# A change to a kernel

A Trainium2 kernel in raw Bass. Each change is traced through the code before it is run; then its result is given, and at the end why.

## The inputs

The reference program's inputs, by name, type and shape:

~~~text
x: float32 [8, 512, 256]
cond_256: float32 [8, 64]
cond_64: float32 [8, 64]
L0_cond_input_basis: float32 [64, 256]
L0_cond_mode_to_rank: float32 [64, 64]
L0_cond_output_basis: float32 [64, 256]
L0_ffn_router_w: float32 [256, 8]
L0_ffn_w1: float32 [8, 256, 512]
L0_ffn_w2: float32 [8, 512, 256]
L1_cond_q_right: float32 [4, 64]
L1_cond_spectral_gate: float32 [1, 1, 1, 64]
L1_ffn_wqkv: float32 [2, 256, 1536]
L1_ffn_q_scale: float32 [2, 64]
L1_ffn_k_scale: float32 [2, 64]
L1_ffn_wo: float32 [2, 512, 256]
L1_ffn_ln_g: float32 [2, 256]
L1_ffn_ln_b: float32 [2, 256]
L1_ffn_w1: float32 [2, 256, 1364]
L1_ffn_b1: float32 [2, 1364]
L1_ffn_w2: float32 [2, 682, 256]
L1_ffn_b2: float32 [2, 256]
~~~

## The kernel

This version passes the check below. Parts that the changes do not touch are left out, as marked.

~~~python
from contextlib import ExitStack
import concourse.bass as bass
from concourse import mybir
from concourse.alu_op_type import AluOpType as ALU
import numpy as np
F32 = mybir.dt.float32
BF16 = mybir.dt.bfloat16
U32 = mybir.dt.uint32
ACT = mybir.ActivationFunctionType
AX = mybir.AxisListType
P = 128
B, T, D = 8, 512, 256
DC = D // P
NW = T // P
K = 64
E, F = 8, 512
FC = F // P
TOP = 2
G = TOP * NW
TILES = TOP * B * T // P + E
PAIRS = TILES // 2
CH = B * NW
MW = K + E
N_MADE = 19
L = 2
H, DH = 8, 64
INNER = H * DH
IC = INNER // P
HID = D * 4 * 2 // 3
HJ = [P] * ((HID - P // 2) // P) + [(HID - P // 2) % P, P // 2]
NJ = len(HJ)
AT = [sum(HJ[:j]) for j in range(NJ)]
FULL = NJ - 2
GATE_AT = [HID + HJ[-1] + AT[j] for j in range(NJ - 1)] + [HID]
MASKED = -1.0e30
LN_EPS = 1e-5
NORM_FLOOR = 1e-24
LN_SHIFT = 2.0 ** 20
class Counter:
    def __init__(self, start=None):
        self.n = dict(start or {})
    def take(self, name, k):
        v = self.n.get(name, 0)
        self.n[name] = v + k
        return v
def window_start(s, l, w):
    return [dict(kind=kind, s=s, l=l, w=w) for kind in ("qkv", "rope", "square_sum", "norm", "turn")]
ORDERS = [line.split() for line in """
# ... lines 49 to 52 left out
""".strip().split("\n")]
def attention_steps(s, l, after, before=None):
    out = []
    for w in range(NW):
        following = window_start(s, l, w + 1) if w + 1 < NW else window_start(*after, 0) if after else []
        following = {x["kind"]: x for x in following}
        for name in ORDERS[w]:
# ... lines 60 to 65 left out
            if name.endswith("'"):
                at_ = (s, l, w - 1) if w else before and (*before, NW - 1)
            if at_:
                out.append(dict(kind=kind, s=at_[0], l=at_[1], w=at_[2], **(dict(g=int(g)) if g else {})))
    if after is None:
        for name in ORDERS[0]:
            if name.endswith("'"):
# ... lines 73 to 75 left out
def ffn_steps(s, l):
    def st(kind, **kw):
        return dict(kind=kind, s=s, l=l, **kw)
    out = [st("wo", c=c) for c in range(DC)] + [st("mean"), st("var"), st("hnorm")]
    out += [st("gate", j=j) for j in range(NJ)] + [st("gelu")]
    out += [st("value", j=j) for j in range(NJ - 1)] + [st("down", c=c) for c in range(DC)]
    return out
def load_steps(s):
    return [dict(kind="load", s=s), dict(kind="rotate", s=s)]
def pick_steps(s):
    return [dict(kind="pick", s=s, k=k) for k in range(TOP)]
def out_steps(s):
    return [dict(kind="out", s=s)]
FFN_AT = [4, 8, 12, 17, 17, 20, 20, 23, 26, 26, 28, 28, 33, 33, 33, 33, 35, 41, 49]
TAIL_AT = [18, 47, 60]
LOAD_AT = [8, 17, 26, 40]
VECTOR_LATER = dict(down=-2, fin=-3, hnorm=-2, mean=-2, out=-3, rr=1, score=-1, square_sum=-1, turn_p=-1, value=-1, var=-3, wo=-1)
SCALAR_LATER = dict(gate=1, gelu=6, load=1, mean=2, qkv=3, score=4, turn=1, var=3)
def own_order(steps, later):
    at = sorted(range(len(steps)), key=lambda n: (n + later.get(steps[n]["kind"], 0), n))
    return [steps[n] for n in at]
def place(attention, other, where):
    out, j = [], 0
    upto = before_next(attention)
    for i, x in enumerate(attention):
        while j < len(other) and min(where[j], upto) <= i:
            out.append(other[j])
            j += 1
        out.append(x)
    return out + other[j:]
def before_next(attention):
    found = [i for i, x in enumerate(attention) if x["kind"] == "qkv" and x["w"] == 0]
    return found[-1] if found else len(attention)
def head_of(g, hh):
    return 4 * (g // 2) + g % 2 + 2 * hh
USES = dict(qkv=3, turn=2, turn_r=1, wo=1, mean=1, var=1, gate=1, value=1, down=1, load=DC, rotate=DC, out=NW)
# ... lines 112 to 141 left out
    def section(att, after, before, other, where):
        return place(attention_steps(*att, after, before), other, where)
# ... lines 144 to 148 left out
    def front(picks):
        return (section((1, 0), (0, 1), (0, 0), ffn_steps(0, 0), ffn_at)
                + section((0, 1), (1, 1), (1, 0), picks + ffn_steps(1, 0), [0] * len(picks) + ffn_at))
# ... lines 152 to 161 left out
def build(nc, x, cond_256, cond_64, L0_cond_input_basis, L0_cond_mode_to_rank, L0_cond_output_basis,
# ... lines 163 to 166 left out
    NP = 3
    USE, WIN, GRP, FFN, OUTS = per["use"], per["win_qkv"], per["grp_pv"], per["ffn"], per["outs"]
    LOADS = per["load"]
    assert per["pick"] == LOADS
    assert USE % NP == 0 and WIN % 4 == 0 and GRP % 4 == 0
    ITER = B // 2
    hid_d = nc.dram_tensor("hid_rows", [P * CH, K], F32, kind="Internal").ap()
    w1p_d = nc.dram_tensor("w1_folded", [E * K, F], F32, kind="Internal").ap()
    slots_y = nc.dram_tensor("slots_y", [TILES * P, D], F32, kind="Internal").ap()
    SY = slots_y.rearrange("(u a p) d -> u p a d", p=P, a=2)
    x1 = nc.dram_tensor("x_after_moe", [B, P, NW, D], F32, kind="Internal").ap()
    with ExitStack() as whole:
        def scope(stack):
            return (lambda name, shape, dt=F32: stack.enter_context(nc.sbuf_tensor(name, shape, dt)),
                    lambda name, shape, dt=F32: stack.enter_context(nc.psum_tensor(name, shape, dt)),
                    lambda name: stack.enter_context(nc.semaphore(name)))
        sb, _, sem = scope(whole)
        ident = sb("ident", [P, P])
        mean_w = sb("mean_w", [P, P])
        ident_bf = sb("ident_bf", [P, P], BF16)
# ... lines 187 to 205 left out
        loaded = sem("loaded")
        small_b = sem("small_b")
        XROW = x.rearrange("b (w p) d -> b p w d", p=P)
        experts = ExitStack()
        sb_e = lambda name, shape, dt=F32: experts.enter_context(nc.sbuf_tensor(name, shape, dt))
        w1m = sb_e("w1m", [P, E, DC, F])
        w2m = sb_e("w2m", [P, E, FC, D])
        tile_w1 = sb_e("tile_w1", [1, TILES], U32)
        idx = sb_e("idx", [P, TILES], U32)
        tile_expert = sb_e("tile_expert", [1, TILES], U32)
        with ExitStack() as st:
            sb, ps, sem = scope(st)
            rw = sb("rw", [P, DC, E])
            basis = sb("basis", [K, D])
            basisT = sb("basisT", [P, DC, K])
            raw = sb("raw", [K, K])
            rawT = sb("rawT", [K, K])
            outb = sb("outb", [K, D])
            outbT = sb("outbT", [P, DC, K])
            c256 = sb("c256", [P, B])
            c64 = sb("c64", [K, B])
            aug = sb("aug", [K, 2 * K])
            row = sb("row", [K, 2 * K])
            below = sb("below", [K, K])
            small = sb("small", [K, 16])
            UT = sb("UT", [K, K])
            mtrT = sb("mtrT", [K, K])
            prod = sb("prod", [K, K])
            srow = sb("srow", [K, 1])
            cs = sb("cs", [K, B])
            base = sb("base", [K, MW])
            qr = sb("qr", [P, 4])
            nql = sb("nql", [P, 4])
            nqr = sb("nqr", [P, 4])
            ql = sb("ql", [P, 4])
            gate = sb("gate", [P, 1])
            ss = sb("ss", [P, 8])
            sq8 = sb("sq8", [P, 2, B])
            Lm = sb("Lm", [P, 4, 4])
            Rm = sb("Rm", [P, 4, 4])
            coef = sb("coef", [P, 4, 4])
            cterm = sb("cterm", [P, 4, 4])
            rtab = sb("rtab", [P, 4, NW, DH])
            sc = sb("sc", [P, L, 4, DH])
# ... lines 250 to 262 left out
            earlier = sb("earlier", [P, P], BF16)
# ... lines 264 to 267 left out
            sizes = [2 * B // 2 * MW, B // 2 * MW], [CH * E, CH * E] + [CH] * 6 + [B * G] * 3 + [TILES]
            starts = [[sum(of[:k]) for k in range(len(of))] for of in sizes]
            parts = [[late[i][:, a:a + n_] for a, n_ in zip(starts[i], sizes[i])] for i in range(2)]
            Z = parts[0][0][0:K, :].rearrange("p (a j n) -> p a j n", a=2, n=MW)
            M = parts[0][1].rearrange("p (j n) -> p j n", n=MW)
# ... lines 273 to 300 left out
            pb = ps("pb", [P, 512])
            rk = ps("rk", [P, 512])
            lnb_b = xb[:, 0, :]
            turn_bank = [tb, [xb[:, 2, :], xb[:, 3, :]]]
            proj_bank = [pb, xb[:, 1, :]]
            tok_bank = [xb[:, b, :] for b in range(4)] + [tb[0], tb[1], pb, rk]
            basis_in = sem("basis_in")
            small_in = sem("small_in")
            small_late = sem("small_late")
            made = sem("made")
            pe_prep = sem("pe_prep")
            v_prep = sem("v_prep")
            p_prep = sem("p_prep")
            a_prep = sem("a_prep")
            x_in = [sem(f"x_in{i}") for i in range(3)]
            x_full = sem("x_full")
            x_copied = sem("x_copied")
            proj_full = sem("proj_full_r")
            projT_done = sem("projT_done")
            w1p_full = sem("w1p_full")
            w1p_copied = sem("w1p_copied")
            w1p_stored = [sem(f"w1p_stored{i}") for i in range(4)]
            lnb_full = sem("lnb_full")
            UT_full = sem("UT_full")
            UT_copied = sem("UT_copied")
            mtr_full = sem("mtr_full")
            mtr_copied = sem("mtr_copied")
            z_ready = sem("z_ready")
            m_full = sem("m_full")
            m_ready = sem("m_ready")
            tok_full = sem("tok_full")
            lg_taken = sem("lg_taken")
            hid_taken = sem("hid_taken")
            hid_stored = sem("hid_stored")
            hits_ready = sem("hits_ready")
            gap_done = sem("gap_done")
            exp_done = sem("exp_done_a")
            totals_full = sem("totals_full")
            totals_ready = sem("totals_ready")
            count_full = sem("count_full")
            spread_ready = sem("spread_ready")
            rank_full = sem("rank_full")
            hot_ready = sem("hot_ready")
            hot_used = sem("hot_used")
            chunk_copied = sem("chunk_copied")
            N_SMALL = 8
            N_LATE = 16
            PREP_QN = 5
            N_POOL = 28
            ROUND = 1.5 * 2.0 ** 23
            with nc.Block() as block:
                @block.sync
                def _(sp):
                    n = [0, 0]
                    def small_load(dst, src, what=small_in):
                        sp.dma_start(dst, src, allow_slow_non_contiguous=True).then_inc(what, 16)
                        n[what is small_late] += 1
                    def load_x(b):
                        sp.dma_start(xin[b % 3][:, :, :], XROW[b]).then_inc(x_in[b % 3], 16)
                    sp.dma_start(raw[:, :], L0_cond_mode_to_rank).then_inc(basis_in, 16)
                    sp.dma_start(basis[:, :], L0_cond_input_basis).then_inc(basis_in, 16)
                    sp.dma_start(outb[:, :], L0_cond_output_basis).then_inc(basis_in, 16)
                    for b in range(3):
                        load_x(b)
                    for half in range(2):
                        small_load(c256[half * K:(half + 1) * K, :], cond_256.rearrange("b k -> k b"))
                        small_load(qr[half * K:(half + 1) * K, :], L1_cond_q_right.rearrange("q k -> k q"))
                        small_load(gate[half * K:(half + 1) * K, :],
                                   L1_cond_spectral_gate.rearrange("a b c k -> k (a b c)"))
                    small_load(c64[:, :], cond_64.rearrange("b k -> k b"))
                    small_load(rw[:, :, :], L0_ffn_router_w.rearrange("(c p) e -> p c e", p=P))
                    def load_w1(e):
                        sp.dma_start(w1m[:, e, :, :], L0_ffn_w1[e].rearrange("(c p) f -> p c f", p=P)
                                     ).then_inc(expert_w1, 16)
# ... lines 375 to 391 left out
                    small_load(b2[:, :, :], L1_ffn_b2.rearrange("l (c p) -> p l c", p=P), small_late)
                    assert n == [N_SMALL, N_LATE], n
                    for e in range(E):
                        sp.dma_start(w2m[:, e, :, :], L0_ffn_w2[e].rearrange("(c p) d -> p c d", p=P)
                                     ).then_inc(expert_w2, 16)
                    for l in range(L):
                        src = L1_ffn_w1[l].rearrange("(c p) n -> p c n", p=P)
                        for to, at_, n_ in ((0, 0, HID), (HID, HID + AT[-1], HJ[-1]), (HID + HJ[-1], HID, AT[-1])):
                            sp.dma_start(w1[:, l, :, to:to + n_], src[:, :, at_:at_ + n_]).then_inc(layer_weights, 16)
                    for l in range(L):
                        sp.dma_start(wqkv[:, l, :, :], L1_ffn_wqkv[l].rearrange("(c p) n -> p c n", p=P)
# ... lines 403 to 417 left out
                def _(pool):
                    pool.memset(ident[:, :], 0.0).then_inc(made, 1)
                    pool.memset(ones[:, :], 1.0).then_inc(made, 1)
                    pool.memset(below[:, :], 0.0).then_inc(made, 1)
                    pool.memset(mask[:, :, :], 0.0).then_inc(made, 1)
                    pool.memset(earlier[:, :], 1.0).then_inc(made, 1)
# ... lines 424 to 446 left out
                    def pool_step(ins):
                        n[0] += 1
                        ins.then_inc(p_prep, 1)
                        pool.wait_ge(p_prep, n[0])
# ... lines 451 to 463 left out
                    QN = n[0]
# ... lines 465 to 473 left out
                    W_, X_, Y_, Z_ = 0, 1, 2, 3
# ... lines 475 to 509 left out
                    pool_step(pool.tensor_copy(offset[:, :], off_i[:, :]))
                    assert n[0] == N_POOL, n[0]
                    pool.wait_ge(small_late, 16 * N_LATE)
                    for l in range(L):
                        for kind in range(4):
                            last = pool.tensor_tensor(tabs[:, l, kind, :, :], rtab[:, kind, :, :],
                                                   sc[:, l, kind, :].unsqueeze(1).to_broadcast([P, NW, DH]), ALU.mult)
                @block.tensor
                def _(pe):
# ... lines 519 to 521 left out
                    def done(mm):
                        n[0] += 1
                        mm.then_inc(pe_prep, 1)
                    done(pe.matmul(rk[0:K, 0:K], raw[:, :], raw[:, :], start=True, stop=True))
                    done(pe.transpose(pb[0:K, 0:K], raw[:, :], ident[0:K, 0:K]))
                    for c in range(DC):
                        pe.transpose(tb[0][:, c * K:(c + 1) * K], outb[:, c * P:(c + 1) * P], ident[0:K, 0:K])
                    for c in range(DC):
                        mm = pe.transpose(tb[1][:, c * K:(c + 1) * K], basis[:, c * P:(c + 1) * P], ident[0:K, 0:K])
                    done(mm)
                    assert n[0] == 3
                    def turn_x(b, c):
                        pe.wait_ge(x_in[b % 3], 16 * (b // 3) + 16)
                        if b >= 2:
                            pe.wait_ge(x_copied, DC * (b - 2) + c + 1)
                        for w in range(NW):
                            mm = pe.transpose(turn_bank[b % 2][c][:, w * P:(w + 1) * P],
                                              xin[b % 3][:, w, c * P:(c + 1) * P], ident[:, :])
                        mm.then_inc(x_full, 1)
                    def proj(b, c):
                        if c == 0:
                            pe.wait_ge(x_copied, DC * b + DC)
                            if b >= 2:
                                pe.wait_ge(projT_done, b - 1)
                        half = slice(b % 2 * K, b % 2 * K + K)
                        mm = pe.matmul(proj_bank[b % 2][half, :], basisT[:, c, :], xT[b % 2][:, c, :],
                                       start=(c == 0), stop=(c == DC - 1))
                        if c == DC - 1:
                            mm.then_inc(proj_full, 1)
                    def fold(e, c):
                        if c == 0:
                            pe.wait_ge(expert_w1, 16 * E)
                            pe.wait_ge(projT_done, B)
                            if e >= 2:
                                pe.wait_ge(w1p_copied, e - 1)
                        mm = pe.matmul(proj_bank[e % 2][0:K, :], outbT[:, c, :], w1m[:, e, c, :],
                                       start=(c == 0), stop=(c == DC - 1))
                        if c == DC - 1:
                            mm.then_inc(w1p_full, 1)
                    def router_product():
                        for c in range(DC):
                            mm = pe.matmul(lnb_b[0:K, K:K + E], outbT[:, c, :], rw[:, c, :],
                                           start=(c == 0), stop=(c == DC - 1))
                        mm.then_inc(lnb_full, 1)
                    beside = [(turn_x, 0, 0), (turn_x, 0, 1)]
                    for b in range(B):
                        if b + 1 < B:
                            beside += [(turn_x, b + 1, 0), (turn_x, b + 1, 1)]
                        beside += [(proj, b, 0), (proj, b, 1)]
                    beside += [(fold, e, c) for e in range(E) for c in range(DC)]
                    for k in range(K):
                        pe.wait_ge(v_prep, 3 + 3 * k)
                        pe.matmul(rk[0:K, k:K + k + 1], ident[0:K, k:k + 1].to_broadcast([K, K]), aug[:, k:K + k + 1],
                                  start=True, stop=True).then_inc(pe_prep, 1)
                        if k >= 4 and beside:
                            do, which, c = beside.pop(0)
                            do(which, c)
                    assert not beside
                    pe.wait_ge(small_in, 16 * N_SMALL)
                    router_product()
                    base_v = 3 + 3 * K
                    pe.wait_ge(v_prep, base_v)
                    pe.transpose(rk[0:K, 0:K], aug[:, K:2 * K], ident[0:K, 0:K]).then_inc(UT_full, 1)
                    pe.wait_ge(UT_copied, 1)
                    pe.wait_ge(w1p_copied, E)
                    pe.matmul(pb[0:K, 0:K], UT[:, :], rawT[:, :], start=True, stop=True).then_inc(mtr_full, 1)
                    pe.wait_ge(z_ready, 1)
                    for par in range(2):
                        mm = pe.matmul(xb[par * K:(par + 1) * K, 0, 0:B // 2 * MW], mtrT[:, :],
                                       Z[:, par, :, :].rearrange("p j n -> p (j n)"), start=True, stop=True)
                    mm.then_inc(m_full, 1)
                    pe.wait_ge(m_ready, 1)
                    for j in range(B // 2):
                        for w in range(NW):
                            for par in range(2):
                                half = slice(par * K, par * K + K)
                                mm = pe.matmul(tok_bank[2 * j + par][:, w * MW:(w + 1) * MW],
                                               projT[half, j, w * P:(w + 1) * P], M[half, j, :], start=True, stop=True)
                                if w == NW - 1:
                                    mm.then_inc(tok_full, 1)
                    all_hits = hits[:, :, :, :, :].rearrange("p b k w e -> p (b k w) e")
                    pe.wait_ge(hits_ready, 1)
                    pe.wait_ge(hid_taken, 3)
                    for e in range(E):
                        mm = pe.matmul(xb[0:K, 1, e:e + 1], all_hits[:, :, e], ones_bf[:, 0:1], start=True, stop=True)
                    mm.then_inc(totals_full, 1)
                    ranks = xb[:, 0, :]
                    pe.matmul(ranks, earlier[:, :], all_hits.rearrange("p g e -> p (g e)"), start=True, stop=False)
                    pe.wait_ge(totals_ready, 1)
                    pe.matmul(xb[:, 1, 2 * E:3 * E], ones_bf[0:K, :], totals[:, :], start=True, stop=True
                              ).then_inc(count_full, 1)
                    pe.wait_ge(spread_ready, 1)
                    pe.matmul(ranks, ones_bf[0:K, :], spread[:, :, :].rearrange("p g e -> p (g e)"),
                              start=False, stop=True).then_inc(rank_full, 1)
                    for b in range(B):
                        pe.wait_ge(hot_ready, b + 1)
                        for g in range(G):
                            mm = pe.matmul(xb[:, 2, 0:2 * TILES], hot_row[b % 2][:, :, g],
                                           hot_id[b % 2][:, :, :, g].rearrange("p a t -> p (a t)"),
                                           start=(b == 0 and g == 0), stop=(b == B - 1 and g == G - 1))
                        mm.then_inc(hot_used, 1)
                @block.vector
                def _(v):
                    n = [0]
                    def step(ins):
                        n[0] += 1
                        ins.then_inc(v_prep, 1)
                        v.wait_ge(v_prep, n[0])
                    v.wait_ge(made, N_MADE)
                    v.wait_ge(pe_prep, 3)
                    v.tensor_copy(rawT[:, :], pb[0:K, 0:K])
                    v.tensor_copy(basisT[:, :, :], tb[1][:, 0:DC * K].rearrange("p (c k) -> p c k", c=DC))
                    v.tensor_copy(outbT[:, :, :], tb[0][:, 0:DC * K].rearrange("p (c k) -> p c k", c=DC))
                    v.tensor_copy(aug[:, K:2 * K], ident[0:K, 0:K])
                    step(v.tensor_scalar(prod[:, :], ident[0:K, 0:K], 1e-4, None, ALU.mult))
                    step(v.tensor_tensor(aug[:, 0:K], rk[0:K, 0:K], prod[:, :], ALU.add))
                    v.tensor_copy(base[:, 0:K], ident[0:K, 0:K])
                    step(v.memset(small[:, :], 0.0))
                    for k in range(K):
                        step(v.tensor_scalar(small[:, 1:2], aug[:, k:k + 1], below[:, k:k + 1], None, ALU.mult))
                        live = slice(k, K + k + 1)
                        v.wait_ge(pe_prep, 3 + k + 1)
                        v.reciprocal(small[:, 0:1], rk[0:K, k:k + 1])
                        step(v.tensor_scalar(row[:, live], rk[0:K, live], small[:, 1:2], None, ALU.mult))
                        step(v.scalar_tensor_tensor(aug[:, live], row[:, live], small[:, 0:1], aug[:, live],
                                                    ALU.mult, ALU.add))
                    step(v.tensor_tensor(row[:, 0:K], aug[:, 0:K], ident[0:K, 0:K], ALU.mult))
                    step(v.tensor_reduce(small[:, 2:3], row[:, 0:K], AX.X, ALU.add))
                    v.wait_ge(UT_full, 1)
                    v.tensor_copy(UT[:, :], rk[0:K, 0:K]).then_inc(UT_copied, 1)
                    v.wait_ge(lnb_full, 1)
                    v.tensor_copy(base[:, K:MW], lnb_b[0:K, K:K + E])
                    v.wait_ge(a_prep, 4)
                    step(v.tensor_scalar(small[:, 5:6], small[:, 4:5], small[:, 4:5], small[:, 2:3],
                                         ALU.mult, ALU.mult))
                    step(v.tensor_scalar(small[:, 6:7], small[:, 5:6], -0.5, 1.5, ALU.mult, ALU.add))
                    v.wait_ge(mtr_full, 1)
                    step(v.tensor_tensor(prod[:, :], pb[0:K, 0:K], rawT[:, :], ALU.mult))
                    v.tensor_copy(mtrT[:, :], pb[0:K, 0:K])
                    step(v.tensor_reduce(small[:, 9:10], prod[:, :], AX.X, ALU.add))
                    step(v.tensor_scalar(small[:, 7:8], small[:, 9:10], 0.0, 2.0, ALU.is_ge, ALU.mult))
                    step(v.tensor_scalar(small[:, 8:9], small[:, 7:8], -1.0, small[:, 6:7], ALU.add, ALU.mult))
                    step(v.tensor_scalar(srow[:, :], small[:, 8:9], small[:, 4:5], None, ALU.mult))
                    step(v.tensor_scalar(cs[:, :], c64[:, :], srow[:, 0:1], None, ALU.mult))
                    for par in range(2):
                        last = v.tensor_tensor(Z[:, par, :, :],
                                               base[:, :].unsqueeze(1).to_broadcast([K, B // 2, MW]),
                                               cs[:, par:B:2].unsqueeze(2).to_broadcast([K, B // 2, MW]), ALU.mult)
                    last.then_inc(z_ready, 1)
                    v.wait_ge(m_full, 1)
                    for par in range(2):
                        half = slice(par * K, par * K + K)
                        last = v.tensor_tensor(M[half, :, :],
                                               xb[half, 0, 0:B // 2 * MW].rearrange("p (j n) -> p j n", j=B // 2),
                                               c256[half, par:B:2].unsqueeze(2).to_broadcast([K, B // 2, MW]), ALU.mult)
                    last.then_inc(m_ready, 1)
                    for b in range(B):
# ... lines 679 to 685 left out
                    def best(of, k, biggest):
                        step(v.tensor_reduce(biggest[:, :], of[:, :, :], AX.X, ALU.max))
                        step(v.tensor_tensor(top[:, :, :], of[:, :, :], biggest[:, :].unsqueeze(2).to_broadcast(by_chunk),
                                             ALU.is_equal))
                        step(v.tensor_tensor(top[:, :, :], top[:, :, :], rev[:, :].unsqueeze(1).to_broadcast(by_chunk),
                                             ALU.mult))
                        step(v.tensor_reduce(first_of[:, :], top[:, :, :], AX.X, ALU.max))
                        return v.tensor_tensor(
                            hits[:, :, k, :, :], top[:, :, :].rearrange("p (b w) e -> p b w e", b=B),
                            first_of[:, :].rearrange("p (b w) -> p b w", b=B).unsqueeze(3).to_broadcast([P, B, NW, E]),
                            ALU.is_equal)
                    step(best(lg, 0, m1))
# ... lines 698 to 700 left out
                    best(lg, 1, m2).then_inc(hits_ready, 1)
                    v.tensor_tensor(gap[:, :], m2[:, :], m1[:, :], ALU.subtract).then_inc(gap_done, 1)
                    v.wait_ge(totals_full, 1)
                    v.tensor_copy(totals[:, :], xb[0:K, 1, 0:E]).then_inc(totals_ready, 1)
                    v.wait_ge(totals_ready, 1)
                    v.tensor_tensor(spread[:, :, :], earlier[0:K, 0:K].unsqueeze(2).to_broadcast([K, K, E]),
                                    totals[:, :].unsqueeze(1).to_broadcast([K, K, E]), ALU.mult).then_inc(spread_ready, 1)
                    v.wait_ge(count_full, 1)
                    step(v.tensor_copy(count[:, :], xb[:, 1, 2 * E:3 * E]))
                    step(v.tensor_tensor(over[:, :, :], count[:, :].unsqueeze(2).to_broadcast([P, E, CH]),
                                         limit[:, :].unsqueeze(1).to_broadcast([P, E, CH]), ALU.is_gt))
                    step(v.tensor_reduce(tiles[:, :], over[:, :, :], AX.X, ALU.add))
                    step(v.tensor_tensor(behind[:, :, :], below_e[:, :, :],
                                         tiles[:, :].unsqueeze(1).to_broadcast([P, E, E]), ALU.mult))
# ... lines 715 to 729 left out
                    for b in range(B):
# ... lines 731 to 736 left out
                        step(v.tensor_tensor(hot_tile[:, :, :], iota_r[:, 0:TILES, :],
                                             tile_bf[:, b, :].unsqueeze(1).to_broadcast([P, TILES, 8]), ALU.is_equal))
                        v.tensor_scalar(hot_id[b % 2][:, 0, :, :], hot_tile[:, :, :], part[:, 0:1], None, ALU.mult)
                        v.tensor_tensor(
                            hot_id[b % 2][:, 1, :, :], hot_tile[:, :, :],
                            chunk[:, b, :, :].rearrange("p k w -> p (k w)").unsqueeze(1).to_broadcast([P, TILES, 8]),
                            ALU.mult).then_inc(hot_ready, 1)
                    tt_ = [1, TILES, E]
                    step(v.tensor_tensor(tile_a[:, :, :], offset[0:1, :].unsqueeze(2).to_broadcast(tt_),
                                         begin[0:1, :].unsqueeze(1).to_broadcast(tt_), ALU.is_ge))
                    step(v.tensor_reduce(tile_f[:, :], tile_a[:, :, :], AX.X, ALU.add))
                    v.tensor_scalar(tile_expert[:, :], tile_f[:, :], -1.0, None, ALU.add)
                    v.tensor_scalar(tile_w1[:, :], tile_f[:, :], -1.0, float(K), ALU.add, ALU.mult)
                    v.wait_ge(chunk_copied, 1)
# ... lines 751 to 753 left out
                    step(v.tensor_scalar(den[:, :], eg[:, :], 1.0, 2.0, ALU.add, ALU.mult))
                    step(v.reciprocal(den[:, :], den[:, :]))
                    wk = wts[:, :, :].rearrange("p b (k w) -> p b k w", k=TOP)
                    dn = den[:, :].rearrange("p (b w) -> p b w", b=B)
# ... lines 758 to 760 left out
                def _(a):
                    for l in range(L):
                        for side in range(2):
                            f = side * HID
                            a.dma_start(b1raw[:, l, side, 0:FULL],
                                        L1_ffn_b1[l, f:f + FULL * P].rearrange("(j p) -> p j", p=P),
                                        allow_slow_non_contiguous=True).then_inc(small_b, 16)
                            for j in range(FULL, NJ):
                                a.dma_start(b1raw[0:HJ[j], l, side, j:j + 1],
                                            L1_ffn_b1[l, f + AT[j]:f + AT[j] + HJ[j]].rearrange("(p o) -> p o", o=1),
                                            allow_slow_non_contiguous=True).then_inc(small_b, 16)
                    a.preload_act_table_set("natural_log_exp_and_others")
                    def copy_x(b, c):
                        a.wait_ge(x_full, b * DC + c + 1)
                        if b >= 2:
                            a.wait_ge(proj_full, b - 1)
                        a.copy(xT[b % 2][:, c, :], turn_bank[b % 2][c][:, :]).then_inc(x_copied, 1)
                    def copy_proj(b):
                        half = slice(b % 2 * K, b % 2 * K + K)
                        a.wait_ge(proj_full, b + 1)
                        a.copy(projT[half, b // 2, :], proj_bank[b % 2][half, :]).then_inc(projT_done, 1)
                    for c in range(DC):
                        copy_x(0, c)
                    for b in range(B):
                        if b + 1 < B:
                            for c in range(DC):
                                copy_x(b + 1, c)
                        copy_proj(b)
                        if b == 2:
                            a.wait_ge(p_prep, PREP_QN)
                            a.activation(ss[:, 2:4], ss[:, 0:2], ACT.Ln).then_inc(a_prep, 1)
                            a.wait_ge(a_prep, 1)
                            a.activation(ss[:, 2:4], ss[:, 2:4], ACT.Exp, scale=-0.5).then_inc(a_prep, 1)
                    for e in range(E):
                        a.wait_ge(w1p_full, e + 1)
                        if e >= 4:
                            a.wait_ge(w1p_stored[e % 4], 16 * (e // 4))
                        a.copy(w1p[e % 4], proj_bank[e % 2][0:K, :]).then_inc(w1p_copied, 1)
                        a.wait_ge(w1p_copied, e + 1)
                        a.dma_start(w1p_d[e * K:(e + 1) * K, :], w1p[e % 4]).then_inc(w1p_stored[e % 4], 16)
                    base_v = 3 + 3 * K
                    a.wait_ge(v_prep, base_v + 2)
                    a.activation(small[:, 3:4], small[:, 2:3], ACT.Ln).then_inc(a_prep, 1)
                    a.wait_ge(a_prep, 3)
                    a.activation(small[:, 4:5], small[:, 3:4], ACT.Exp, scale=-0.5).then_inc(a_prep, 1)
                    for b in range(B):
                        a.wait_ge(lg_taken, b + 1)
                        a.copy(hidtok[:, b * NW:(b + 1) * NW, :],
                               tok_bank[b][:, 0:NW * MW].rearrange("p (w n) -> p w n", w=NW)[:, :, 0:K]
                               ).then_inc(hid_taken, 1)
                    a.wait_ge(gap_done, 1)
                    a.activation(eg[:, :], gap[:, :], ACT.Exp).then_inc(exp_done, 1)
                    a.wait_ge(hot_used, B)
                    a.copy(chunk_sum[:, :], xb[:, 2, TILES:2 * TILES]).then_inc(chunk_copied, 1)
        with ExitStack() as st:
            sb, ps, sem = scope(st)
            NB = 6
            hx = [sb(f"hx{i}", [P, 2, K]) for i in range(NB)]
            w1x = [sb(f"w1x{i}", [P, F]) for i in range(NB)]
            xs = [sb(f"xs{i}", [P, P]) for i in range(2)]
            tanh = [sb(f"tanh{i}", [P, FC, P]) for i in range(2)]
            hT = [sb(f"hT{i}", [P, 2, FC, P]) for i in range(2)]
            yt = [sb(f"yt{i}", [P, 2, D]) for i in range(NB)]
# ... lines 824 to 837 left out
            def wait_done(eng, s, value):
                if not (isinstance(value, int) and value <= 0):
                    eng.wait_ge(s, value)
            def pairs_walk(eng, one):
                with eng.Fori(0, PAIRS // NB - 1) as i:
                    for k in range(NB):
                        one(i * NB + k, k, i, PAIRS)
                for k in range(NB):
                    one(PAIRS - NB + k, k, PAIRS // NB - 1, NB - k)
            with nc.Block() as block:
                @block.sync
                def _(sp):
                    def fetch(u, k):
                        for par in range(2):
                            row_ = sp.value_load(tile_w1[0:1, bass.ds(u * 2 + par, 1)], min_val=0, max_val=(E - 1) * K)
                            sp.dma_start(w1x[k][par * K:(par + 1) * K, :], w1p_d[bass.ds(row_, K), :]).then_inc(w1_in[k], 16)
# ... lines 854 to 856 left out
                    def one(u, k, i, left):
                        sp.wait_ge(y_copied, u * 2 + 3)
                        sp.dma_start(SY[u], yt[k][:, :, :]).then_inc(y_stored[k], 16)
                        if left > NB:
                            fetch(u + NB, k)
# ... lines 862 to 865 left out
                def _(pool):
                    for u in range(PAIRS):
                        if u >= NB:
                            pool.wait_ge(x_full, u - NB + 1)
                        for par in range(2):
                            t = 2 * u + par
                            pool.indirect_dma_start(
                                out=hx[u % NB][:, par, :], out_offset=None, in_=hid_d,
                                in_offset=bass.IndirectOffsetOnAxis(ap=idx[:, t:t + 1], axis=0)
                            ).then_inc(pair_in[u % NB], 16)
                @block.tensor
                def _(pe):
                    def turn_x(u, k, n):
                        pe.wait_ge(pair_in[k], n * 32 + 32)
                        wait_done(pe, xs_done, u)
                        pe.transpose(xb[:, :], hx[k][:, :, :].rearrange("p a r -> p (a r)"), ident[:, :]).then_inc(x_full, 1)
                    def up(u, k, n):
                        pe.wait_ge(w1_in[k % NB], n * 32 + 32)
                        pe.wait_ge(xs_done, u + 1)
                        for j in range(FC):
                            for par in range(2):
                                half = slice(par * K, par * K + K)
                                mm = pe.matmul(ub[k % 2][par][:, j, :], w1x[k % NB][half, j * P:(j + 1) * P],
                                               xs[k % 2][half, :], start=True, stop=True)
                        mm.then_inc(u_full, 1)
                    def down(u, k):
                        for par in range(2):
                            e = pe.value_load(tile_expert[0:1, bass.ds(u * 2 + par, 1)], min_val=0, max_val=E - 1)
                            pe.wait_ge(h_done, u * 2 + (par + 1))
                            if par == 0:
                                pe.wait_ge(y_copied, u * 2 + 1)
                            for j in range(FC):
                                mm = pe.matmul(yb[par][:, 0:D], hT[k % 2][:, par, j, :],
                                               w2m[:, bass.ds(e, 1), j, :].rearrange("p o d -> p (o d)"),
                                               start=(j == 0), stop=(j == FC - 1))
                            mm.then_inc(y_full, 1)
                    def one(u, k, i, left):
                        if left > 2:
                            turn_x(u + 2, (k + 2) % NB, i + (k + 2) // NB)
                        if left > 1:
                            up(u + 1, k + 1, i + (k + 1) // NB)
                        down(u, k)
# ... lines 908 to 917 left out
                    def silu(u, k):
                        for par in range(2):
                            v.wait_ge(tanh_done, u * 2 + (par + 1))
                            v.scalar_tensor_tensor(hT[k % 2][:, par, :, :], tanh[par][:, :, :], 1.0, ub[k % 2][par][:, :, :],
                                                   ALU.add, ALU.mult).then_inc(h_done, 1)
                    def one(u, k, i, left):
                        if left > 1:
                            silu(u + 1, k + 1)
                        v.wait_ge(y_full, u * 2 + 2)
                        v.wait_ge(y_stored[k], i * 16 + 16)
                        v.tensor_copy(yt[k][:, 1, :], yb[1][:, 0:D]).then_inc(y_copied, 1)
# ... lines 929 to 933 left out
                    def copy_x(u, k):
                        a.wait_ge(x_full, u + 1)
                        a.copy(xs[k % 2][:, :], xb[:, :]).then_inc(xs_done, 1)
                    def act(u, k):
                        a.wait_ge(u_full, u + 1)
                        for par in range(2):
                            wait_done(a, h_done, u * 2 + (par - 1))
                            a.activation(tanh[par][:, :, :], ub[k % 2][par][:, :, :], ACT.Tanh, scale=0.5
                                         ).then_inc(tanh_done, 1)
                    def one(u, k, i, left):
                        if left > 2:
                            copy_x(u + 2, k + 2)
                        if left > 1:
                            act(u + 1, k + 1)
                        a.wait_ge(y_full, u * 2 + 1)
                        a.wait_ge(y_stored[k], i * 16 + 16)
                        a.copy(yt[k][:, 0, :], yb[0][:, 0:D]).then_inc(y_copied, 1)
# ... lines 951 to 955 left out
        with ExitStack() as st:
# ... lines 957 to 1032 left out
            def at(count, i, per_body, mul=1, add=0):
                return i * (per_body * mul) + (count * mul + add)
            def wait(eng, s, value):
                if not (isinstance(value, int) and value <= 0):
                    eng.wait_ge(s, value)
            def wait_taken(eng, u, i):
                eng.wait_ge(proj_taken[u % NP], at(u // NP, i, USE // NP, 1, 1))
            def wait_full(eng, u, i):
                eng.wait_ge(proj_full, at(u, i, USE, 1, 1))
                return pj[u % NP]
            def xs(s, c, t0=0, n=T):
                return xT[s][:, c, 1 - c + t0:1 - c + t0 + n]
            def walk(eng, one, later):
                for st in own_order(first, later):
                    one(st, 0)
                with eng.Fori(0, ITER - 1) as i:
                    for st in own_order(body, later):
                        one(st, i)
                for st in own_order(last, later):
                    one(st, ITER - 1)
            def move_p(eng, copy, st, i):
                g = st["grp"]
                n = 2 if st["w"] else 1
                eng.wait_ge(pt_full, at(g, i, GRP, 1, 1))
                wait(eng, pv_done, at(g, i, GRP, 1, -3))
                copy(pT[:, g % 4, :, 0:n, :], pt[g % 2][:, :, 0:n, :]).then_inc(pt_taken[g % 2], 1)
            with nc.Block() as block:
                @block.sync
                def _(sp):
                    def fetch(n):
                        sp.dma_start(x1tok[:, :, :], XROW[n]).then_inc(loaded, 16)
                    def fetch_again(n):
                        sp.dma_start(x1out[:, :, :], x1[n]).then_inc(reloaded, 16)
# ... lines 1066 to 1094 left out
                def _(pe):
# ... lines 1096 to 1105 left out
                    def bank(u, i):
                        wait(pe, proj_taken[u % NP], at(u // NP, i, USE // NP))
                        return pj[u % NP]
                    def one(st, i):
# ... lines 1110 to 1203 left out
                        elif kind == "mean":
                            pe.wait_ge(xsum_ready, at(st["ffn"], i, FFN, 1, 1))
                            o = bank(u, i)
                            pe.matmul(o[:, :], mean_w[:, :], xsq[:, 0, :], start=True, stop=True).then_inc(proj_full, 1)
                        elif kind == "var":
                            pe.wait_ge(var_in, at(st["ffn"], i, FFN, 1, 1))
                            o = bank(u, i)
                            pe.matmul(o[:, :], mean_w[:, :], xsq[:, 0, :], start=True, stop=True).then_inc(proj_full, 1)
                        elif kind in ("gate", "value"):
                            j = st["j"]
# ... lines 1214 to 1353 left out
                def _(v):
# ... lines 1355 to 1362 left out
                    def one(st, i):
# ... lines 1364 to 1392 left out
                        elif kind == "square_sum":
# ... lines 1394 to 1399 left out
                            v.wait_ge(summed, at(win, i, WIN, 1, 1))
                            v.tensor_scalar(ss[:, :], ss[:, :], NORM_FLOOR, None, ALU.max).then_inc(floored, 1)
                        elif kind == "norm":
                            win = st["win"]
                            v.wait_ge(added, at(win, i, WIN, 1, 1))
                            v.wait_ge(norm_ready, at(win, i, WIN, 1, 1))
                            v.tensor_tensor(
                                roped[:, :, :].rearrange("p k (h d) -> p (k h) d", h=H),
                                direct[:, :, :].rearrange("p k (h d) -> p (k h) d", h=H),
                                rn[:, :].unsqueeze(2).to_broadcast([P, 2 * H, DH]), ALU.mult).then_inc(rope_done, 1)
                        elif kind == "score":
                            n = 2 * P if w else P
# ... lines 1412 to 1424 left out
                        elif kind == "rr":
                            win = st["win"]
                            wait(v, o_ready, at(win, i, WIN))
                            v.wait_ge(exp_done, at(win, i, WIN, 4, 4))
                            v.reciprocal(rr[:, :], rs[:, win % 2, :]).then_inc(inverted, 1)
                            v.wait_ge(inverted, at(win, i, WIN, 2, 1))
                            v.tensor_copy(rr_wide[:, :, :], rr[:, :].unsqueeze(2).to_broadcast([P, H, DH])
# ... lines 1432 to 1495 left out
_INS = ["x", "cond_256", "cond_64", "L0_cond_input_basis", "L0_cond_mode_to_rank", "L0_cond_output_basis",
# ... lines 1497 to 1499 left out
def kernel(**inputs):
# ... lines 1501 to 1506 left out
    for name in _INS + ["rotary"]:
        a = rotary_tables() if name == "rotary" else _np.ascontiguousarray(inputs[name])
        arrays[f"in_{name}_dram"] = a
        args.append(nc.dram_tensor(f"in_{name}_dram", a.shape, _mybir.dt.from_np(a.dtype), kind="ExternalInput").ap())
    args.append(nc.dram_tensor("out_0_dram", (B, T, D), F32, kind="ExternalOutput").ap())
# ... lines 1512 to 1515 left out
~~~

## The check

Each version is built for the chip and then run in the instruction-level simulator with its race detector on. The run must end, and the outputs must be finite and agree with the reference within bounds. A version can fail by a data race, a semaphore race, a deadlock, NaN or inf, wrong values, a read of memory that it has not written, or a refusal by the build. The simulator fills memory that was never written with NaN and refuses most reads of bytes that still belong to an earlier tile.

## Change 1, to the kernel above

~~~diff
--- before.py
+++ after.py
@@ -13,6 +13,7 @@
 DC = D // P
 NW = T // P
 K = 64
+Q = 32
 E, F = 8, 512
 FC = F // P
 TOP = 2
@@ -224,8 +225,16 @@
             outbT = sb("outbT", [P, DC, K])
             c256 = sb("c256", [P, B])
             c64 = sb("c64", [K, B])
-            aug = sb("aug", [K, 2 * K])
-            row = sb("row", [K, 2 * K])
+            aug = sb("aug", [K, K])
+            elim = sb("elim", [K, 2, Q])
+            diag = sb("diag", [K, Q])
+            across = [sb(f"across{i}", [K, Q]) for i in range(2)]
+            factor = [sb(f"factor{i}", [K, 2]) for i in range(2)]
+            EQ = sb("EQ", [Q, Q])
+            GQ = sb("GQ", [Q, Q])
+            HQ = sb("HQ", [Q, Q])
+            EHQ = sb("EHQ", [K, Q])
+            row = sb("row", [K, Q])
             below = sb("below", [K, K])
             small = sb("small", [K, 16])
             UT = sb("UT", [K, K])
@@ -321,7 +330,7 @@
             w1p_copied = sem("w1p_copied")
             w1p_stored = [sem(f"w1p_stored{i}") for i in range(4)]
             lnb_full = sem("lnb_full")
-            UT_full = sem("UT_full")
+            quad_full = sem("quad_full")
             UT_copied = sem("UT_copied")
             mtr_full = sem("mtr_full")
             mtr_copied = sem("mtr_copied")
@@ -346,6 +355,10 @@
             N_SMALL = 8
             N_LATE = 16
             PREP_QN = 5
+            PER = 5 * Q - 2
+            AT_1 = 5 + PER
+            AT_2 = AT_1 + 5
+            AT_3 = AT_2 + 3 + PER
             N_POOL = 28
             ROUND = 1.5 * 2.0 ** 23
             with nc.Block() as block:
@@ -569,19 +582,24 @@
                             beside += [(turn_x, b + 1, 0), (turn_x, b + 1, 1)]
                         beside += [(proj, b, 0), (proj, b, 1)]
                     beside += [(fold, e, c) for e in range(E) for c in range(DC)]
-                    for k in range(K):
-                        pe.wait_ge(v_prep, 3 + 3 * k)
-                        pe.matmul(rk[0:K, k:K + k + 1], ident[0:K, k:k + 1].to_broadcast([K, K]), aug[:, k:K + k + 1],
-                                  start=True, stop=True).then_inc(pe_prep, 1)
-                        if k >= 4 and beside:
+                    def run_beside(n_):
+                        for _ in range(n_):
                             do, which, c = beside.pop(0)
                             do(which, c)
-                    assert not beside
+                    lo, hi = slice(0, Q), slice(Q, K)
+                    run_beside(20)
+                    pe.wait_ge(v_prep, AT_1)
+                    pe.matmul(rk[lo, K:K + Q], elim[lo, 1, :], aug[lo, hi], start=True, stop=True).then_inc(quad_full, 1)
+                    run_beside(1)
+                    pe.wait_ge(v_prep, AT_2)
+                    pe.matmul(rk[hi, K + Q:K + 2 * Q], GQ[:, :], HQ[:, :], start=True, stop=True).then_inc(quad_full, 1)
+                    pe.matmul(rk[hi, K + 2 * Q:K + 3 * Q], HQ[:, :], EQ[:, :], start=True, stop=True).then_inc(quad_full, 1)
+                    run_beside(len(beside))
                     pe.wait_ge(small_in, 16 * N_SMALL)
                     router_product()
-                    base_v = 3 + 3 * K
-                    pe.wait_ge(v_prep, base_v)
-                    pe.transpose(rk[0:K, 0:K], aug[:, K:2 * K], ident[0:K, 0:K]).then_inc(UT_full, 1)
+                    pe.wait_ge(v_prep, AT_3)
+                    pe.matmul(rk[lo, K + 3 * Q:K + 4 * Q], EHQ[hi, :], elim[hi, 1, :], start=True, stop=True
+                              ).then_inc(quad_full, 1)
                     pe.wait_ge(UT_copied, 1)
                     pe.wait_ge(w1p_copied, E)
                     pe.matmul(pb[0:K, 0:K], UT[:, :], rawT[:, :], start=True, stop=True).then_inc(mtr_full, 1)
@@ -632,23 +650,55 @@
                     v.tensor_copy(rawT[:, :], pb[0:K, 0:K])
                     v.tensor_copy(basisT[:, :, :], tb[1][:, 0:DC * K].rearrange("p (c k) -> p c k", c=DC))
                     v.tensor_copy(outbT[:, :, :], tb[0][:, 0:DC * K].rearrange("p (c k) -> p c k", c=DC))
-                    v.tensor_copy(aug[:, K:2 * K], ident[0:K, 0:K])
+                    v.tensor_copy(elim[0:Q, 1, :], ident[0:Q, 0:Q])
+                    v.tensor_copy(elim[Q:K, 1, :], ident[Q:K, Q:K])
+                    v.tensor_copy(diag[0:Q, :], ident[0:Q, 0:Q])
+                    v.tensor_copy(diag[Q:K, :], ident[Q:K, Q:K])
                     step(v.tensor_scalar(prod[:, :], ident[0:K, 0:K], 1e-4, None, ALU.mult))
-                    step(v.tensor_tensor(aug[:, 0:K], rk[0:K, 0:K], prod[:, :], ALU.add))
+                    step(v.tensor_tensor(elim[0:Q, 0, :], rk[0:Q, 0:Q], prod[0:Q, 0:Q], ALU.add))
+                    step(v.tensor_tensor(aug[:, :], rk[0:K, 0:K], prod[:, :], ALU.add))
                     v.tensor_copy(base[:, 0:K], ident[0:K, 0:K])
                     step(v.memset(small[:, :], 0.0))
-                    for k in range(K):
-                        step(v.tensor_scalar(small[:, 1:2], aug[:, k:k + 1], below[:, k:k + 1], None, ALU.mult))
-                        live = slice(k, K + k + 1)
-                        v.wait_ge(pe_prep, 3 + k + 1)
-                        v.reciprocal(small[:, 0:1], rk[0:K, k:k + 1])
-                        step(v.tensor_scalar(row[:, live], rk[0:K, live], small[:, 1:2], None, ALU.mult))
-                        step(v.scalar_tensor_tensor(aug[:, live], row[:, live], small[:, 0:1], aug[:, live],
-                                                    ALU.mult, ALU.add))
-                    step(v.tensor_tensor(row[:, 0:K], aug[:, 0:K], ident[0:K, 0:K], ALU.mult))
-                    step(v.tensor_reduce(small[:, 2:3], row[:, 0:K], AX.X, ALU.add))
-                    v.wait_ge(UT_full, 1)
-                    v.tensor_copy(UT[:, :], rk[0:K, 0:K]).then_inc(UT_copied, 1)
+                    step(v.memset(UT[:, :], 0.0))
+                    def eliminate(r):
+                        for k in range(Q):
+                            to = across[k % 2]
+                            by = factor[k % 2]
+                            step(v.transpose(to[r, :], elim[r, 0, k:k + 1].to_broadcast([Q, Q])))
+                            step(v.reciprocal(small[r, 0:1], to[r, k:k + 1]))
+                            step(v.tensor_scalar(by[r, :], elim[r, :, k], small[r, 0:1], -1.0, ALU.mult, ALU.mult))
+                            if k < Q - 1:
+                                v.scalar_tensor_tensor(elim[r, 0, k + 1:Q], to[r, k + 1:Q], by[r, 0:1], elim[r, 0, k + 1:Q],
+                                                       ALU.mult, ALU.add).then_inc(v_prep, 1)
+                                v.scalar_tensor_tensor(elim[r, 1, k + 1:Q], to[r, k + 1:Q], by[r, 1:2], elim[r, 1, k + 1:Q],
+                                                       ALU.mult, ALU.add).then_inc(v_prep, 1)
+                                v.wait_ge(v_prep, n[0] + 1)
+                                n[0] += 2
+                    lo, hi = slice(0, Q), slice(Q, K)
+                    eliminate(lo)
+                    assert n[0] == AT_1, n
+                    step(v.tensor_tensor(row[lo, :], elim[lo, 0, :], diag[lo, :], ALU.mult))
+                    step(v.tensor_reduce(small[lo, 2:3], row[lo, :], AX.X, ALU.add))
+                    v.reciprocal(small[lo, 1:2], small[lo, 2:3]).then_inc(v_prep, 1)
+                    v.transpose(EQ[:, :], elim[lo, 1, :]).then_inc(v_prep, 1)
+                    n[0] += 2
+                    v.tensor_copy(UT[lo, lo], elim[lo, 1, :])
+                    v.wait_ge(quad_full, 1)
+                    v.tensor_copy(GQ[:, :], rk[lo, K:K + Q])
+                    v.wait_ge(v_prep, n[0])
+                    step(v.tensor_scalar(HQ[:, :], rk[lo, K:K + Q], small[lo, 1:2], None, ALU.mult))
+                    assert n[0] == AT_2, n
+                    v.wait_ge(quad_full, 2)
+                    step(v.tensor_tensor(elim[hi, 0, :], aug[hi, hi], rk[hi, K + Q:K + 2 * Q], ALU.subtract))
+                    v.wait_ge(quad_full, 3)
+                    step(v.tensor_scalar(EHQ[hi, :], rk[hi, K + 2 * Q:K + 3 * Q], -1.0, None, ALU.mult))
+                    eliminate(hi)
+                    step(v.tensor_copy(UT[hi, hi], elim[hi, 1, :]))
+                    assert n[0] == AT_3, n
+                    step(v.tensor_tensor(row[hi, :], elim[hi, 0, :], diag[hi, :], ALU.mult))
+                    step(v.tensor_reduce(small[hi, 2:3], row[hi, :], AX.X, ALU.add))
+                    v.wait_ge(quad_full, 4)
+                    v.tensor_copy(UT[lo, hi], rk[lo, K + 3 * Q:K + 4 * Q]).then_inc(UT_copied, 1)
                     v.wait_ge(lnb_full, 1)
                     v.tensor_copy(base[:, K:MW], lnb_b[0:K, K:K + E])
                     v.wait_ge(a_prep, 4)
@@ -798,8 +848,7 @@
                         a.copy(w1p[e % 4], proj_bank[e % 2][0:K, :]).then_inc(w1p_copied, 1)
                         a.wait_ge(w1p_copied, e + 1)
                         a.dma_start(w1p_d[e * K:(e + 1) * K, :], w1p[e % 4]).then_inc(w1p_stored[e % 4], 16)
-                    base_v = 3 + 3 * K
-                    a.wait_ge(v_prep, base_v + 2)
+                    a.wait_ge(v_prep, AT_3 + 2)
                     a.activation(small[:, 3:4], small[:, 2:3], ACT.Ln).then_inc(a_prep, 1)
                     a.wait_ge(a_prep, 3)
                     a.activation(small[:, 4:5], small[:, 3:4], ACT.Exp, scale=-0.5).then_inc(a_prep, 1)
~~~

### Trace

1. Hunks in order.
 - `Q = 32` is added.
 - `aug` and `row` shrink. New SBUF buffers: `elim`, `diag`, `across`, `factor`, `EQ`, `GQ`, `HQ`, `EHQ`.
 - Semaphore `UT_full` becomes `quad_full`. Constants `PER`, `AT_1`, `AT_2`, `AT_3` are added.
 - TensorE: the 64-trip loop with `pe.wait_ge(v_prep, 3 + 3 * k)` goes. In its place come `run_beside(20)`, `run_beside(1)`, the rest of `beside`, and four quadrant matmuls into `rk` columns 64 to 191.
 - VectorE: elimination is done in two 32-row halves with its own transposes, then `UT` is assembled.
 - ScalarE: the wait becomes `AT_3 + 2`.

2. Counts of `v_prep`. Steps before elimination: `prod` 1, `elim[0:Q, 0]` 2, `aug` 3, `small` 4, `UT` 5. Each trip k = 0..30 adds 3 + 2 and k = 31 adds 3, so 158 = `5 * Q - 2`, and `AT_1` = 163. Then `row` 164, the reduce 165, reciprocal and transpose 167, `HQ` 168 = `AT_2`. Next `elim[hi, 0]` 169, `EHQ` 170, elimination 328, the `UT[hi, hi]` copy 329 = `AT_3` = 168 + 3 + 158. ScalarE waits for 331, reached after the second `small[hi, 2:3]` reduce. The asserts hold.

3. Arithmetic. In trip k the transpose of a broadcast column gives `to[i, j] = A[j, k]`. `by` is minus column k over the pivot, for both planes of `elim`. Plane 0 updates columns k+1 to 31, so column k keeps its pivot. Plane 1 becomes the product of (I - e_k l_k^T), which is the inverse transposed of L, the upper factor that `UT` held before. Blocks: G = inverse(L11) A12, H = G over the pivots, Schur complement A22 - G^T H, `EHQ` = -L21 inverse(L11), and the last matmul gives the upper right block. The values agree.

4. Ordering inside `eliminate`. At k = 0 the two `scalar_tensor_tensor` each increment, and the wait is only for the first. Does the next trip read the second's result too early? The transpose of k = 1 reads plane 0 alone, and its `step` waits for n+3, after both. `by` then reads both planes. `across` and `factor` alternate, so k = 1 does not overwrite what the second instruction of k = 0 still reads. At k = 31 there is no update. That suspicion falls away.

5. Operand legality. Transposes are 32 by 32 and stay within the VectorE block the Trainium skill's VectorE page allows. SBUF input pairs share a start quadrant. Matmul operands start at partition 0 or 32, outputs likewise, and the largest `rk` column is 191 of 512. Nothing is refused on the printed lines.

6. Now the removed waits. In the old loop `if k >= 4 and beside:` ran an entry only after `pe.wait_ge(v_prep, 3 + 3 * k)`, that is 15 at k = 4. What did that order? VectorE, before its first `step`, runs

 `v.tensor_copy(rawT[:, :], pb[0:K, 0:K])`
 `v.tensor_copy(basisT[:, :, :], tb[1][:, 0:DC * K]...)`
 `v.tensor_copy(outbT[:, :, :], tb[0][:, 0:DC * K]...)`

 So `v_prep` at 15 implied that all three reads of `pb`, `tb[1]` and `tb[0]` were done.

7. In the new code `run_beside(20)` stands straight after the preparatory transposes and the `done` calls (helpers are only defined between), ahead of `pe.wait_ge(v_prep, AT_1)`. First entry: `turn_x(0, 0)`. Its waits are `pe.wait_ge(x_in[b % 3], 16 * (b // 3) + 16)`, which is `x_in[0]` at 16, a DMA from the sync queue; `if b >= 2` is false, so no `x_copied` wait. It then writes `turn_bank[0][0][:, w * P:(w + 1) * P]`, and `turn_bank = [tb, ...]` makes that `tb[0]`, columns 0 to 511. Does anything order it after the `outbT` copy, which reads `tb[0]` columns 0 to 127? The x load is not conditioned on VectorE: `load_x(0)` is issued right after three basis loads. VectorE starts its copies on `made` at `N_MADE` and `pe_prep` at 3, neither of which holds TensorE back. No printed wait orders the write after the read.

8. The second entry, `turn_x(0, 1)`, writes `tb[1]` likewise, against the `basisT` copy. So both PSUM tiles can be overwritten before VectorE takes `outb` and `basis` transposed. The Trainium skill's overview says engines run in parallel and synchronize only through semaphores; its PSUM page adds that a TensorE write and a VectorE read on one bank and quadrant raise a collision.

9. Entry 5 is `proj(0, 0)`. It waits for `x_copied` at 2, which ScalarE raises from `x_full` alone. It then reads `basisT[:, 0, :]` and writes `pb[0:K]`, while VectorE writes `basisT` and reads `pb` for `rawT`. Neither is ordered by `v_prep` any more. The first `v_prep` wait on TensorE comes after all 20 entries. These are two more unordered pairs.

10. Later place: `v.wait_ge(quad_full, 2)` lets VectorE read `rk[hi, K + Q:K + 2 * Q]` while the next matmul, counted as the third `quad_full`, writes `rk[hi, K + 2 * Q:K + 3 * Q]`. Columns are disjoint, but the bank and the quadrant (partitions 32 to 63) are the same, with no order between them: a bank conflict, met later than step 7.

11. Deadlock check. Entries 1 to 20 reach `turn_x(4, 1)` and depend on x loads and ScalarE copies, not on `quad_full`. VectorE's waits for 1, 2 and 3 are fed before the folds, and the fourth needs only `AT_3` and the router product. The load lines after 375 are left out, but no new cycle shows in the printed lines.

12. Weighing. The arithmetic, counts and operands hold. The lost `v_prep` wait leaves `tb[0]`, `tb[1]`, `pb` and `basisT` unordered between TensorE and VectorE, on every schedule as far as semaphores go. Stale or NaN values could follow from it, but the unordered accesses come first. The forecast is a data race at the `tb` transposes of x, with the `rk` bank conflict behind it.

Verdict before the run: it fails with a data race (chance of passing: 4 in 100).

### Result

The version failed with a data race.

~~~text
PsumBankConflict: PSUM bank conflict (core 0): PE WRITE(tb0) and the earlier DVE READ(tb0) both use PSUM bank 4, partitions 0-31, and nothing orders them: the earlier instruction is DVE instruction #3 and engine PE is only synchronized with DVE instructions through #0.
Prior Instruction I-602 : DVE TensorCopy out=[dt.float32@outbT_set:[[128, 128], [1, 128]]] in=[dt.float32@tb0_set:[[512, 128], [1, 128]]] 
Current Instruction I-301 :  PE Matmult wait:S[x_in0]>=16 out=[dt.float32@tb0_set:[[512, 128], [1, 128]]] in=[dt.float32@ident_set:[[128, 128], [1, 128]], dt.float32@xin0_set:[[1024, 128], [1, 128]]] start_tensor_calc=True stop_tensor_calc=True is_transpose=True tile_size=(128, 128) tile_position=(0, 0) 
~~~

## Trying a fix

Steps 6 to 8 found it: I-301 is `turn_x(0, 0)` writing `tb0`; I-602, DVE instruction #3, is the `outbT` copy. PE knows DVE only through #0. Waiting on `v_prep` before `run_beside(20)` also closes step 9; step 10 needs `quad_full` at 3.

~~~diff
--- before.py
+++ after.py
@@ -588,4 +588,5 @@
                             do(which, c)
                     lo, hi = slice(0, Q), slice(Q, K)
+                    pe.wait_ge(v_prep, 5)
                     run_beside(20)
                     pe.wait_ge(v_prep, AT_1)
@@ -689,7 +690,6 @@
                     step(v.tensor_scalar(HQ[:, :], rk[lo, K:K + Q], small[lo, 1:2], None, ALU.mult))
                     assert n[0] == AT_2, n
-                    v.wait_ge(quad_full, 2)
+                    v.wait_ge(quad_full, 3)
                     step(v.tensor_tensor(elim[hi, 0, :], aug[hi, hi], rk[hi, K + Q:K + 2 * Q], ALU.subtract))
-                    v.wait_ge(quad_full, 3)
                     step(v.tensor_scalar(EHQ[hi, :], rk[hi, K + 2 * Q:K + 3 * Q], -1.0, None, ALU.mult))
                     eliminate(hi)
~~~

Count 5 is the `UT` memset, behind all reads of `tb` and `pb` and the write of `basisT`, and VectorE reaches it needing only `made` and `pe_prep`, so no cycle arises. The third `quad_full` matmul waits for nothing beyond `AT_2`, so the merged wait is fed. No count changes. The remaining risk is a fault that the early stop hid: a left-out use of `v_prep`, or a bound missed by the new elimination. Chance of passing: 85 in 100.

The patched version passed the check.

The pass confirms that both waits suffice and that they bring no deadlock; no run tested either hunk alone, and the patched version was not run on a chip. The patch cures the fault. It gives up VectorE's Schur subtraction beside the third quadrant matmul, and side work before the `UT` memset. By the code, count 1, the `prod` step, already stands behind the copies out of `tb` and `pb`; no run tested that smaller wait. In the forecast, "behind all reads of `tb` and `pb`" is too wide: VectorE reads `pb` again after `mtr_full`.

## Why change 1 failed

Two engines that touch one PSUM bank and the same quadrant need an order between them, by the message and by the PSUM page. Before the change, the loop's wait on `v_prep` gave VectorE's early copies that order.

On a chip the engines run unsynchronized too: by the PSUM page an overlap raises `PSUM_COLLISION` with wrong reads, and an earlier write would destroy `outb`'s transpose. Whether the timing meets there is not run.

The trace in hindsight. Steps 6 and 7 decided it. Step 8's `tb[1]` pair and step 9's `pb` and `basisT` pairs are the same gap; the message does not name them, and the patched version's first wait on `v_prep` closes them all.

Step 10's conflict in `rk` holds by the code, but the failing run stopped before it and no run reported it. The patched version removes it by holding VectorE's read until the third `quad_full` increment.

The counts 163, 168, 329 and 331 recompute correctly. Two details of step 11 are false. The twentieth entry of `beside` is `turn_x(5, 1)`, and `turn_x(4, 1)` is the sixteenth. The fourth `quad_full` also needs more than `AT_3` and the router product: TensorE reaches that matmul only after the remaining 27 entries of `beside`, folds included, and after the wait on `small_in`. Neither slip brings a cycle on the printed lines, and the run of the patched version ended.

To carry over. When a loop whose wait gated side work is removed, list what that wait implied about the other engine's earlier reads and writes, and check that the side work's first trips, where `if b >= 2` skips its own guards, still have a wait covering them.
